# A change to a kernel

A Trainium2 kernel in raw Bass. Each change is traced through the code before it is run; then its result is given, and at the end why.

## The inputs

From the reference program:

~~~python
kernel_name = 'mk_flamingo_gated_d4_seqx_r8_20a6da'
~~~

The reference program's inputs, by name, type and shape:

~~~text
x: float32 [4, 256, 256]
ctx_1024: float32 [4, 256, 128]
fside_BxS2xS2_0: float32 [4, 256, 256]
g_xattn: float32 [4]
g_ffn: float32 [4]
L0_xattn_Wq: float32 [128, 128]
L0_xattn_bq: float32 [128]
L0_xattn_Wk: float32 [128, 128]
L0_xattn_bk: float32 [128]
L0_ffn_gate_W_packed: int32 [2048, 128]
L0_ffn_gate_scales: float32 [2048, 8]
L0_ffn_up_W_packed: int32 [2048, 128]
L0_ffn_up_scales: float32 [2048, 8]
L0_ffn_down_W_packed: int32 [256, 1024]
L0_ffn_down_scales: float32 [256, 64]
L1_ffn_Wr: float32 [16, 256]
L1_ffn_bias: float32 [16]
L1_ffn_Wg: float32 [16, 256, 128]
L1_ffn_Wu: float32 [16, 256, 128]
L1_ffn_Wd: float32 [16, 128, 256]
L1_ffn_sWg: float32 [256, 128]
L1_ffn_sWu: float32 [256, 128]
L1_ffn_sWd: float32 [128, 256]
L2_xattn_Wq: float32 [256, 256]
L2_xattn_bq: float32 [256]
L2_xattn_Wk: float32 [128, 256]
L2_xattn_bk: float32 [256]
L2_xattn_Wv: float32 [128, 256]
L2_xattn_bv: float32 [256]
L2_xattn_Wkv_dca: float32 [128, 512]
L2_xattn_bkv_dca: float32 [512]
L2_xattn_qn_w: float32 [16]
L2_xattn_qn_b: float32 [16]
L2_xattn_kn_w: float32 [16]
L2_xattn_kn_b: float32 [16]
L2_xattn_kn_dca_w: float32 [16]
L2_xattn_kn_dca_b: float32 [16]
L2_xattn_Wo: float32 [256, 256]
L2_xattn_bo: float32 [256]
L2_ffn_ln_w: float32 [256]
L2_ffn_ln_b: float32 [256]
L2_ffn_W1: float32 [1024, 256]
L2_ffn_b1: float32 [1024]
L2_ffn_W2: float32 [256, 1024]
L2_ffn_b2: float32 [256]
L3_xattn_in_proj_w: float32 [256, 128]
L3_xattn_conv_w: float32 [256, 1, 4]
L3_xattn_conv_b: float32 [256]
L3_xattn_x_proj_w: float32 [40, 256]
L3_xattn_dt_proj_w: float32 [256, 8]
L3_xattn_dt_proj_b: float32 [256]
L3_xattn_A_log: float32 [256, 16]
L3_xattn_D: float32 [256]
L3_ffn_gate_w: float32 [8, 256]
L3_ffn_gate_proj: float32 [8, 176, 256]
L3_ffn_up_proj: float32 [8, 176, 256]
L3_ffn_down_proj: float32 [8, 256, 176]
~~~

## The kernel

This version passes the check below. Parts that the changes do not touch are left out, as marked.

~~~python
from contextlib import ExitStack
import concourse.bass as bass
from concourse import mybir
P = 128
B, S, D, C = 4, 256, 256, 128
T = B * S
NT = T // P
KD = D // P
HALF = T // 2
TPH = HALF // P
LN_EPS = 1e-5
ROUND = 12582912.0
ALU = mybir.AluOpType
ACT = mybir.ActivationFunctionType
AX = mybir.AxisListType
# ... lines 16 to 25 left out
        self.eng, self.sem, self.n = eng, sem, 0
    def mark(self, ins):
        ins.then_inc(self.sem, 1)
        self.n += 1
    def settle(self):
        self.eng.wait_ge(self.sem, self.n)
    def link(self, ins):
        self.mark(ins)
        self.settle()
def build(nc, a, out):
    with ExitStack() as ctx:
        def sb(name, shape, dt=F32):
            return ctx.enter_context(nc.sbuf_tensor(name, shape, dt))
        s_out = ctx.enter_context(nc.semaphore("out_stored"))
        held = []
        def sem(name):
            held.append(nc.alloc_semaphore(name=name))
            return held[-1]
# ... lines 44 to 49 left out
        ps = ctx.enter_context(nc.psum_tensor("ps", [P, 8, 512], F32))
# ... lines 51 to 53 left out
        hT = sb("hT", [P, KD, T])
        ctxT = sb("ctxT", [P, T])
# ... lines 56 to 70 left out
        regA = sb("regA", [P, 12288])
        g8 = sb("g8", [P, 8])
        rt3, rt7 = sb("rt3", [P, KD, 16]), sb("rt7", [P, KD, 8])
# ... lines 74 to 79 stand in the diff
        high = ExitStack()
        regC = high.enter_context(nc.sbuf_tensor("regC", [P, WORDS_C], F32, side="right"))
        class Arena:
            def __init__(self, *regs):
                self.regs = [[r, 0, r.shape[1]] for r in regs]
            def take(self, shape, dt=F32):
                n = 1
                for s in shape:
                    n *= s
                words = n if dt in (F32, I32, U32) else (n + 1) // 2
                words = (words + 7) // 8 * 8
                for r in self.regs:
                    if r[1] + words <= r[2]:
                        v = r[0][:, r[1]:r[1] + (n if dt in (F32, I32, U32) else n // 2)]
                        r[1] += words
                        break
                else:
                    raise ValueError(f"arena full for {shape}: {[(q[1], q[2]) for q in self.regs]}")
                if dt != F32:
                    v = v.bitcast(dt)
                if len(shape) > 1:
                    names = "abcde"[:len(shape)]
                    v = v.rearrange(f"p ({' '.join(names)}) -> p {' '.join(names)}",
                                    **{k: s for k, s in zip(names[1:], shape[1:])})
                return v
# ... lines 105 to 109 left out
        def norm_on_vector(dve, v, s_var, s_sd, s_h, interleave=False, src=x, dst=h):
# ... lines 111 to 129 left out
        def turn_on_tensor(pe, src, bank0, s_src, src_at, s_turned, dst_psum=None, idn=None, after=None):
# ... lines 131 to 141 left out
        def turned(bank, pt=None):
# ... lines 143 to 273 left out
        NST, DTR, TAPS = 16, 8, 4
# ... lines 275 to 277 left out
        cw = arS.take([KD, TAPS + 3])
# ... lines 279 to 288 left out
        def stage1():
# ... lines 290 to 328 left out
            with nc.Block("stage1") as block:
# ... lines 330 to 392 left out
                    def row(g, j):
                        hf, n = divmod(g, NST)
                        if g == 0:
                            pe.wait_ge(s_max, KD)
                        else:
                            pe.wait_ge((s_bu, s_hc)[j], g)
                        r = j * NST + n
                        nc.tensor.matmul(ps[:, 6 + j, :], selb[0:3 * NBC, r:r + 1].broadcast_to([3 * NBC, P]),
                                         bcs[0:3 * NBC, hf * HALF:(hf + 1) * HALF],
                                         start=True, stop=True).then_inc((s_b, s_c)[j], 1)
# ... lines 403 to 472 left out
                def _(dve):
# ... lines 474 to 530 left out
                    def scan_group(g):
# ... lines 532 to 546 left out
                        for k in range(KD):
                            ins = nc.vector.tensor_tensor(hc[:, g % 2, k, :], hs[:, k, :], ps[:, 7, :], ALU.mult)
# ... lines 549 to 836 left out
        s_w3, s_w7 = (ctx.enter_context(nc.semaphore(n)) for n in ("w3_loaded", "w7_loaded"))
        NE3, NE7, F7 = 16, 8, 176
        KD_SLOTS = 2 * T
        NC3 = NE3 + 1
        UW3, NB3 = 4 * P + D, (KD_SLOTS + NE3 * (P - 1)) // P
        W3 = regB[:, 0:NC3 * UW3]
# ... lines 843 to 914 left out
        def turn_w5(pe, wq5, s_wq, s_wqT):
# ... lines 916 to 921 left out
            for k in range(FF // P):
                for o in range(KD):
                    c0 = (k % 4) * D + o * P
# ... lines 925 to 927 left out
        def keep_w5(act, s_wqT):
            act.wait_ge(s_wqT, 1)
# ... lines 930 to 935 stand in the diff
            fsize = [min(P, F - i * P) for i in range(FT)]
            GU = 2 * F
            DOWN = KD * GU
            NG, NY = 4, 4
            NR = 2 * NT
            lg, ex = ar.take([NT, E]), ar.take([NT, E])
            top, idx, idf, wk = ar.take([NT, 8]), ar.take([NT, 8], U32), ar.take([NT, 2]), ar.take([NT, 2])
            col = ar.take([3, NT])
            oh = ar.take([2, NT, E])
            both = ar.take([NT, E], BF16)
# ... lines 946 to 959 left out
            xg = ar.take([NG, D])
# ... lines 961 to 964 left out
            yk = ar.take([2, NT, D])
# ... lines 966 to 971 stand in the diff
                 "var sd h hTp hT v lg ein exp hrow unit both rank tokr ohr inv eb rid "
                 "xTp xT gu sil itm iTp iT y yo x").split())
            s_got = [sem(f"{tag}_got{i}") for i in range(NG)]
            s_st = [sem(f"{tag}_stored{i}") for i in range(NY)]
# ... lines 976 to 990 stand in the diff
                    if store:
# ... lines 992 to 994 left out
                                         x[:, hf * TPH:(hf + 1) * TPH, :]).then_inc(s_out, 16)
# ... lines 996 to 1001 stand in the diff
                        if b >= NG:
                            pool.wait_ge(s_xTp, b - NG + 1)
                        nc.gpsimd.indirect_dma_start(xg[:, b % NG, :], None, h_rows,
                                                     bass.IndirectOffsetOnAxis(rowid[:, b:b + 1], 0)).then_inc(s_got[b % NG], 16)
# ... lines 1006 to 1015 left out
                def _(act):
# ... lines 1017 to 1036 left out
                    for i in range(NB + 1):
                        if i < NB:
# ... lines 1039 to 1047 stand in the diff
                    turn_on_tensor(pe, h, 2, s_h, lambda t: t + 1, s_hTp)
                    pe.wait_ge(s_hT, NT // 2)
# ... lines 1050 to 1057 left out
                    flat = both.rearrange("p t e -> p (t e)")
# ... lines 1059 to 1111 left out
                    for i in range(NB + NS + 3):
# ... lines 1113 to 1118 left out
                            gate_up(i - 1, at[i - 1])
                        if 2 <= i <= NB + NS + 1:
# ... lines 1121 to 1126 stand in the diff
                def _(dve):
                    v = Steps(dve, s_v)
                    norm_on_vector(dve, v, s_var, s_sd, s_h)
# ... lines 1130 to 1135 stand in the diff
                        v.link(nc.vector.tensor_tensor(lg, psl, bias[:, :].unsqueeze(1).broadcast_to([P, NT, E]), ALU.add))
                        v.link(nc.vector.tensor_reduce(col[:, 0, :], lg, AX.X, ALU.max))
                        nc.vector.tensor_tensor(lg, lg, over(col[:, 0, :]), ALU.subtract).then_inc(s_ein, 1)
# ... lines 1139 to 1191 left out
                    for k in range(2):
                        o = slice(k * NT, (k + 1) * NT)
                        ins = nc.vector.tensor_tensor(tokr[:, o, 1, :], ohb[:, o, :],
# ... lines 1195 to 1230 left out
                    for i in range(1, NB + NS + 3):
# ... lines 1232 to 1235 left out
                        if i >= 3:
                            if i - 3 < NB:
                                keep_rows(i - 3)
                            else:
# ... lines 1240 to 1246 stand in the diff
                        v.link(nc.vector.scalar_tensor_tensor(x[:, t, :], yk[:, 0, t, :], wk[:, t, 0:1], x[:, t, :],
                                                              ALU.mult, ALU.add))
# ... lines 1249 to 1326 stand in the diff
                            sp.wait_ge(s_lhc, g - 1)
                        for j in range(2):
                            sp.dma_start(rows_l[:, g % 2, j, :], bc_rows[j * NST + n, HALF:T].partition_broadcast(P)
# ... lines 1330 to 1377 stand in the diff
                        pool.wait_ge(s_lhc, g + 1)
                        if g >= 1:
                            pool.wait_ge(s_ly, 16 * g)
                        nc.gpsimd.dma_start(yssm[:, :, HALF:T], hcl[:, g % 2], accum_op=ALU.add).then_inc(s_ly, 16)
                    pool.wait_ge(s_ly, 16 * NLATE)
# ... lines 1383 to 1416 stand in the diff
                            act.wait_ge(s_pv, NH // 2 * (b - 1))
                        dst = (k4T, q4T, q4T)[i]
                        blks = slice(hf * NBLK // 2, (hf + 1) * NBLK // 2)
                        nc.scalar.copy(flat(dst[:, b % 2, blks]), flat(ps[:, 2 * hf:2 * hf + 2, :])).then_inc(s_Te, 1)
# ... lines 1421 to 1425 left out
                    def evacuate_values(j):
                        act.wait_ge(s_pv, j + 1)
                        if j >= 2:
                            act.wait_ge(s_pt, j - 1)
                        nc.scalar.copy(pvT[0:VW, j % 2, :], ps[0:VW, 6 + j % 2, :]).then_inc(s_pe, 1)
                    def late_decays(g):
# ... lines 1432 to 1438 stand in the diff
                            src = dt_late[:, k, :].rearrange("p (b l) -> p b l", b=2)[:, :, 1:S]
                            nc.scalar.activation(dAl[:, g % 2, k, :, 1:S], src, ACT.Exp,
                                                 scale=alog_late[:, k, n:n + 1]).then_inc(s_ldA, 1)
# ... lines 1442 to 1459 left out
                    for i in range(4):
                        act.wait_ge(s_oP, i + 1)
# ... lines 1462 to 1493 stand in the diff
                            for t in range(2):
                                c0 = (blk % 2) * S + t * P
                                m = nc.tensor.transpose(ps[:, blk // 2, c0:c0 + P],
                                                        flat(src[:, b % 2, t])[:, blk * P:(blk + 1) * P], ident[:, :])
                        m.then_inc(s_T, 1)
                    def maximum_scores(b, g):
# ... lines 1500 to 1502 left out
                        for i in range(4):
                            hd = h0 + i
# ... lines 1505 to 1509 left out
                    def prepare(b, slot):
# ... lines 1511 to 1519 left out
                        elif MAX0 <= slot < MAX0 + 8:
                            if slot == MAX0:
                                pe.wait_ge(s_Te, 6 * b + 4)
                            maximum_scores(b, slot - MAX0)
                        elif slot == TM:
                            pe.wait_ge(s_qm, b + 1)
# ... lines 1526 to 1531 stand in the diff
                            pe.wait_ge(s_p, n - 1)
                        r = slice(HC * (hd % 2), HC * (hd % 2) + KA)
# ... lines 1534 to 1537 left out
                        m.then_inc(s_s2, 1)
                    def values(n):
# ... lines 1540 to 1547 stand in the diff
                            m = nc.tensor.matmul(ps[0:VW, 6 + j % 2, (n % 2) * S:(n % 2 + 1) * S], vaug[:, 2 * b + kt, hd, :],
                                                 prob[:, n % 4, kt * S:(kt + 1) * S], start=kt == 0, stop=kt == 1)
                        if n % 2:
                            m.then_inc(s_pv, 1)
                    def turn_values(j):
                        pe.wait_ge(s_pe, j + 1)
                        for i in range(4):
# ... lines 1555 to 1562 stand in the diff
                            if b >= 0:
                                if n + 1 < NHB and slot + 1 < NH:
                                    scores(n + 1)
                                values(n)
                                if n >= 2 and n % 2 == 0:
# ... lines 1568 to 1577 stand in the diff
                        for k in range(KD):
                            m = nc.tensor.matmul(ps[:, 4 + t // 2, (t % 2) * D:(t % 2 + 1) * D], hT[:, k, t * P:(t + 1) * P],
                                                 wo[:, k, :], start=k == 0, stop=k == KD - 1)
                        if t % 2:
                            m.then_inc(s_fin, 1)
                @block.vector
# ... lines 1584 to 1624 stand in the diff
                        for src, pad, lo, his, s_done in (
                                (kview, kpad, HD, (0, 2 * HD), s_kp), (groups(q), qpad, 2 * HD, (0, HD), s_qp))[which:which + 1]:
                            dst = pad[:, b % 2].rearrange("p t g d -> p (t g) d").bitcast(F32R)
                            sv = src[:, 2 * b * NH:2 * (b + 1) * NH, :]
                            for c0 in his:
                                v.mark(nc.vector.tensor_copy(dst[:, :, c0:c0 + HD], sv))
                            v.settle()
                            nc.vector.tensor_tensor(dst[:, :, lo:lo + HD], sv, dst[:, :, 0:HD].bitcast(F32),
                                                    ALU.subtract).then_inc(s_done, 1)
                    def maxima(b, g):
# ... lines 1635 to 1637 left out
                        dst = nm[:, b % 2, t, h0:h0 + 4, :].rearrange("p (c j) d -> p j c d", j=2)
# ... lines 1639 to 1658 left out
                    def late_step(g, step):
                        wide = lambda j: rows_l[:, g % 2, j, :].unsqueeze(1).broadcast_to([P, KD, HALF])
# ... lines 1661 to 1675 left out
                        else:
# ... lines 1677 to 1687 stand in the diff
                            n = b * NH + slot
# ... lines 1689 to 1694 left out
                            if n in late_at:
# ... lines 1696 to 1702 stand in the diff
                            if b + 2 < B and step == 1:
                                affine_heads(b + 2)
                            if b + 2 < B and step == 2 and b >= 0:
                                dve.wait_ge(s_T, 3 * (b + 1))
                            if b + 2 < B and step in ((2, 3) if b >= 0 else (1,)):
# ... lines 1708 to 1713 stand in the diff
                        v.link(nc.vector.tensor_tensor(q[:, 2 * i:2 * i + 2, :], ps[:, 4 + i, :].rearrange("p (t n) -> p t n", t=2),
                                                       bo.unsqueeze(1).broadcast_to([P, 2, D]), ALU.add))
# ... lines 1716 to 1863 left out
        with (nc.sbuf_tensor("k4T", [P, 2, NBLK, S], F32R) as k4T,
              nc.sbuf_tensor("q4T", [P, 2, NBLK, S], F32R) as q4T,
              nc.sbuf_tensor("regD", [P, WORDS_B - 4 * NBLK * S], F32) as regD):
            stage4(k4T, q4T, regD)
        regB = low.enter_context(nc.sbuf_tensor("regB2", [P, WORDS_B], F32))
# ... lines 1869 to 1943 left out
~~~

## The check

Each version is built for the chip and then run in the instruction-level simulator with its race detector on. The run must end, and the outputs must be finite and agree with the reference within bounds. A version can fail by a data race, a semaphore race, a deadlock, NaN or inf, wrong values, a read of memory that it has not written, or a refusal by the build. The simulator fills memory that was never written with NaN and refuses most reads of bytes that still belong to an earlier tile. The race detector takes semaphore waits and drains, with what follows from them, as order. Queue order serves between TensorE's matmuls and transposes, except in the row-tile case below; on another engine it does not order a compute instruction's write after an earlier compute instruction's read, whatever the distance. It also counts as data races, when nothing orders them, two engines on one PSUM bank and 32-partition quadrant, reads included; two matmuls from different row tiles of one tiling mode into one bank and quadrant; and two Pool instructions in which different Q7 cores both read or both write the same 16 partitions, the cores being counted from each operand's start partition. A wait on an engine's compute instruction covers its earlier compute instructions. Most reads of SBUF or PSUM bytes last written under another tensor's name are refused, padding included.

## Change 1, to the kernel above

~~~diff
--- before.py
+++ after.py
@@ -74,6 +74,8 @@
         h_rows = nc.dram_tensor("h_rows", (T, D), F32).ap()
         y_rows = nc.dram_tensor("y_rows", (31 * P, D), F32).ap()
         bias3 = sb("bias3", [P, 16])
+        qn, kn, mask = sb("qn", [P, 2, 16]), sb("kn", [P, 2, 2, 16]), sb("mask4", [P, 2, 2])
+        bvc = sb("bvc", [P, 2, KD])
         WORDS_B = WORDS_C = 13056
         low = ExitStack()
         regB = low.enter_context(nc.sbuf_tensor("regB", [P, WORDS_B], F32))
@@ -930,6 +932,67 @@
             nc.scalar.copy(W1q[:, :, :], psb[:, 2:4, 0:FF])
             act.wait_ge(s_wqT, 2)
             nc.scalar.copy(W2q[:, :, :].rearrange("p (b k) n -> p b (k n)", b=2), psb[:, 4:6, 0:FF])
+        s_w4 = ctx.enter_context(nc.semaphore("w4_loaded"))
+        NH, HD, NDCA = 16, 16, 16
+        HPAD, EPS4 = 2 * HD, 1e-6
+        NMAIN = S - NDCA
+        NG4 = 2 * NH
+        kv = regC[:, 0:NT * D].rearrange("p (t n) -> p t n", t=NT)
+        HELD4 = 4688
+        REST_C = slice(NT * D, WORDS_C - HELD4)
+        held4 = Arena(regC[:, WORDS_C - HELD4:])
+        wkv4, bkv4 = held4.take([2, 2 * D]), held4.take([2, 2 * D])
+        wq4 = held4.take([3, D])
+        bq4 = wq4[:, 2, :]
+        wk4 = held4.take([2, D])
+        ctxm, ctxd = held4.take([B, P]), held4.take([B, P])
+        mean4 = held4.take([3, 3 * NH])
+        st4, dev4 = held4.take([2, NG4]), held4.take([B, NG4])
+        LOADS4 = 12 + 16
+        heads = lambda w: w.rearrange("p t (g d) -> p (t g) d", d=HD)
+        keys_of = lambda w: w.rearrange("p t (g d) -> p (t g) d", d=HPAD)[:, :, 0:HD]
+        def load_w4(sp):
+            row = lambda nm, n: a[nm].partition_broadcast(n)
+            for dst, src in ((wkv4[:, 0, :], a["q4_wkv"]), (wkv4[:, 1, :], a["q4_wdca"]), (wq4[:, 0:2, :], a["q4_wq"]),
+                             (bkv4[:, 0, :], row("q4_bkv", P)), (bkv4[0:NMAIN - P, 1, :], row("q4_bkv", NMAIN - P)),
+                             (bkv4[NMAIN - P:P, 1, :], row("q4_bdca", NDCA)), (bq4, row("q4_bq", P)),
+                             (mask[:, :, :], a["q4_mask"]), (qn[:, :, :], row("q4_qn", P)), (kn[:, 0], row("q4_kn", P)),
+                             (kn[0:NMAIN - P, 1], row("q4_kn", NMAIN - P)), (kn[NMAIN - P:P, 1], row("q4_kd", NDCA))):
+                sp.dma_start(dst, src).then_inc(s_w4, 16)
+        def load_bv4(sp):
+            for j, nm in enumerate(("q4_bkv", "q4_bdca")):
+                cols = a[nm].rearrange("(k g two d) -> two g d k", k=KD, two=2, d=HD)[1]
+                for g in range(P // HD):
+                    sp.dma_start(bvc[g * HD:(g + 1) * HD, j, :], cols[g], allow_slow_non_contiguous=True).then_inc(s_w4, 16)
+        def split_context(pool, s_ctx):
+            c = ctxT[:, :].rearrange("p (b two n) -> p b two n", two=2, n=P)[:, :, 1, :]
+            nc.gpsimd.tensor_copy(ctxm[:, :, 0:NMAIN - P], c[:, :, 0:NMAIN - P]).then_inc(s_ctx, 1)
+            nc.gpsimd.memset(ctxm[:, :, NMAIN - P:P], 0.0).then_inc(s_ctx, 1)
+            nc.gpsimd.memset(ctxd[:, :, 0:NMAIN - P], 0.0).then_inc(s_ctx, 1)
+            nc.gpsimd.tensor_copy(ctxd[:, :, NMAIN - P:P], c[:, :, NMAIN - P:P]).then_inc(s_ctx, 1)
+        def center_weights(dve, v, s_cw):
+            dve.wait_ge(s_w4, 16 * LOADS4)
+            parts = ((keys_of(wkv4), heads(wk4)), (keys_of(bkv4), keys_of(bkv4)), (heads(wq4), heads(wq4)))
+            for i, (w, _) in enumerate(parts):
+                v.mark(nc.vector.tensor_reduce(mean4[:, i, 0:w.shape[1]], w, AX.X, ALU.add))
+            v.settle()
+            for i, (w, _) in enumerate(parts):
+                m = mean4[:, i, 0:w.shape[1]]
+                v.mark(nc.vector.tensor_scalar(m, m, 1.0 / HD, None, ALU.mult))
+            v.settle()
+            for i, (w, dst) in enumerate(parts):
+                n = w.shape[1]
+                nc.vector.tensor_tensor(dst, w, mean4[:, i, 0:n].unsqueeze(2).broadcast_to([P, n, HD]),
+                                        ALU.subtract).then_inc(s_cw, 1)
+        def project_keys(pe, b, s_k4):
+            for j in range(2):
+                o = ps[:, 6 + b % 2, j * D:(j + 1) * D]
+                if j == 0:
+                    m = nc.tensor.matmul(o, ctxT[:, 2 * b * P:(2 * b + 1) * P], wk4[:, 0, :], start=True, stop=True)
+                else:
+                    nc.tensor.matmul(o, ctxm[:, b, :], wk4[:, 0, :], start=True, stop=False)
+                    m = nc.tensor.matmul(o, ctxd[:, b, :], wk4[:, 1, :], start=False, stop=True)
+            m.then_inc(s_k4, 1)
         def sparse_moe(tag, E, F, NB, W, WE, router, gate_col, s_weights, loads, ar, shared=False, bias=None,
                        with_w5=False, store=False):
             FT = -(-F // P)
@@ -966,6 +1029,9 @@
             if with_w5:
                 raw5, wq5, tmp5, am5 = ar.take([2, KD * FF]), ar.take([2, KD * FF], BF16), ar.take([QW]), ar.take([3, QW // BLK])
                 s_wq, s_wqT = sem(f"{tag}_wq"), sem(f"{tag}_wqT")
+                s_ctx, s_cw, s_k4, s_k4e, s_k4b, s_k4q, s_k4v, s_k4s = (
+                    sem(f"{tag}_keys_" + n) for n in "ctx cw mm kept bias sq var root".split())
+                sq4 = xg.rearrange("p n d -> p (n d)").rearrange("p (n d) -> p n d", n=2)
             NS = NT if shared else 0
             (s_var, s_sd, s_h, s_hTp, s_hT, s_v, s_lg, s_ein, s_exp, s_hrow, s_unit, s_both, s_rank, s_tokr, s_ohr, s_inv, s_eb, s_rid,
              s_xTp, s_xT, s_gu, s_sil, s_itm, s_iTp, s_iT, s_y, s_yo, s_x) = (sem(f"{tag}_" + n) for n in (
@@ -976,15 +1042,19 @@
             s_yk = [sem(f"{tag}_yk{i}") for i in range(NT)]
             over = lambda v: v.unsqueeze(2).broadcast_to([P, NT, E])
             xrows = out.rearrange("b (h p) d -> p (b h) d", p=P)
+            KEYS_AT = [NB + 1 + 2 * b for b in range(B)]
             with nc.Block(tag) as block:
                 @block.sync
                 def _(sp):
                     if with_w5:
+                        load_w4(sp)
                         load_w5(sp, raw5)
                     for i in range(2):
                         sp.wait_ge(s_h, NT // 2 * (i + 1))
                         sp.dma_start(h_rows.rearrange("(t p) d -> p t d", p=P)[:, i * NT // 2:(i + 1) * NT // 2, :],
                                      h[:, i * NT // 2:(i + 1) * NT // 2, :]).then_inc(s_hrow, 16)
+                    if with_w5:
+                        load_bv4(sp)
                     for b in range(NB):
                         sp.wait_ge(s_yo, b + 1)
                         sp.dma_start(y_rows[b * P:(b + 1) * P, :], yo[:, b % NY, :]).then_inc(s_st[b % NY], 16)
@@ -996,6 +1066,8 @@
                         sp.wait_ge(s_out, 32)
                 @block.gpsimd
                 def _(pool):
+                    if with_w5:
+                        split_context(pool, s_ctx)
                     pool.wait_ge(s_hrow, 32)
                     pool.wait_ge(s_rid, 1)
                     for b in range(NB):
@@ -1039,9 +1111,25 @@
                             keep_x(i)
                         if i >= 1:
                             silu(i - 1)
+                    def keep_keys(b):
+                        act.wait_ge(s_k4, b + 1)
+                        nc.scalar.copy(kv[:, 2 * b:2 * b + 2, :].rearrange("p t n -> p (t n)"),
+                                       ps[:, 6 + b % 2, :]).then_inc(s_k4e, 1)
                     for u in range(NB, NB + NS):
                         silu(u)
+                        if with_w5 and u - 2 in KEYS_AT:
+                            keep_keys(KEYS_AT.index(u - 2))
                     if with_w5:
+                        keep_keys(B - 1)
+                        for b in range(B):
+                            act.wait_ge(s_k4b, b + 1)
+                            if b >= 2:
+                                act.wait_ge(s_k4v, b - 1)
+                            nc.scalar.activation(sq4[:, b % 2, :], kv[:, 2 * b:2 * b + 2, :].rearrange("p t n -> p (t n)"),
+                                                 ACT.Square).then_inc(s_k4q, 1)
+                        for b in range(B):
+                            act.wait_ge(s_k4v, b + 1)
+                            nc.scalar.activation(dev4[:, b, :], dev4[:, b, :], ACT.Sqrt).then_inc(s_k4s, 1)
                         keep_w5(act, s_wqT)
                 @block.tensor
                 def _(pe):
@@ -1121,6 +1209,15 @@
                             turn_hidden(i - 2)
                         if i >= 3:
                             down(i - 3, at[i - 3])
+                        if with_w5 and i - 3 in KEYS_AT:
+                            b = KEYS_AT.index(i - 3)
+                            if b == 0:
+                                pe.wait_ge(s_ctx, 4)
+                                pe.wait_ge(s_cw, 3)
+                                pe.wait_ge(s_yo, NB)
+                            elif b >= 2:
+                                pe.wait_ge(s_k4e, b - 1)
+                            project_keys(pe, b, s_k4)
                     if with_w5:
                         turn_w5(pe, wq5, s_wq, s_wqT)
                 @block.vector
@@ -1130,6 +1227,8 @@
                     nc.vector.tensor_scalar(tri[:, :], iota[:, :], pcol[:, 0:1], None, ALU.is_gt).then_inc(s_unit, 1)
                     nc.vector.memset(ones[:, :], 1.0).then_inc(s_unit, 1)
                     nc.vector.memset(unit, 1.0).then_inc(s_unit, 1)
+                    if with_w5:
+                        center_weights(dve, v, s_cw)
                     dve.wait_ge(s_lg, 1)
                     psl = ps[:, 6, 0:NT * E].rearrange("p (t e) -> p t e", e=E)
                     if shared:
@@ -1240,7 +1339,33 @@
                                 add_shared(i - 3)
                         if with_w5:
                             quantize_w5(dve, v, i, raw5, wq5, tmp5, am5, s_wq)
+                    def key_biases(b):
+                        dve.wait_ge(s_k4e, b + 1)
+                        k_ = heads(kv[:, 2 * b:2 * b + 2, :])
+                        nc.vector.tensor_tensor(k_, k_, keys_of(bkv4), ALU.add).then_inc(s_k4b, 1)
+                    def key_variances(b):
+                        dve.wait_ge(s_k4q, b + 1)
+                        v.link(nc.vector.tensor_reduce(st4[:, b % 2, :], sq4[:, b % 2, :].rearrange("p (g d) -> p g d", d=HD),
+                                                       AX.X, ALU.add))
+                        nc.vector.tensor_scalar(dev4[:, b, :], st4[:, b % 2, :], 1.0 / HD, EPS4, ALU.mult,
+                                                ALU.add).then_inc(s_k4v, 1)
+                    def scale_keys(b):
+                        dve.wait_ge(s_k4s, b + 1)
+                        dve.wait_ge(s_k4q, b + 1)
+                        v.link(nc.vector.reciprocal(dev4[:, b, :], dev4[:, b, :]))
+                        k_ = heads(kv[:, 2 * b:2 * b + 2, :])
+                        v.link(nc.vector.tensor_tensor(k_, k_, dev4[:, b, :].unsqueeze(2).broadcast_to([P, NG4, HD]), ALU.mult))
+                    def affine_keys(b):
+                        k_ = kv[:, 2 * b:2 * b + 2, :].rearrange("p t (g d) -> p t g d", d=HD)
+                        for row, op in ((0, ALU.mult), (1, ALU.add)):
+                            v.link(nc.vector.tensor_tensor(k_, k_, kn[:, :, row, :].unsqueeze(2).broadcast_to([P, 2, NH, HD]), op))
                     for t in range(NT):
+                        if with_w5:
+                            for step in (key_biases, key_variances, scale_keys)[t // 2:t // 2 + 1]:
+                                step(2 * (t % 2))
+                                step(2 * (t % 2) + 1)
+                            if t == NT - 2:
+                                affine_keys(0)
                         dve.wait_ge(s_yk[t], 32)
                         if shared:
                             dve.wait_ge(s_x, t + 1)
@@ -1249,78 +1374,56 @@
                         nc.vector.scalar_tensor_tensor(x[:, t, :], yk[:, 1, t, :], wk[:, t, 1:2], x[:, t, :],
                                                        ALU.mult, ALU.add).then_inc(s_x, 1)
         def stage3():
-            sparse_moe("stage3", NE3, P, NB3, W3, UW3, rt3, 5, s_w3, 7, Arena(regA, regC), shared=True, bias=bias3,
+            sparse_moe("stage3", NE3, P, NB3, W3, UW3, rt3, 5, s_w3, 7, Arena(regA, regC[:, REST_C]), shared=True, bias=bias3,
                        with_w5=True)
-        NH, HD, NDCA = 16, 16, 16
-        HPAD = 2 * HD
-        SCALE4, EPS4 = HD ** -0.5, 1e-6
-        NMAIN = S - NDCA
+        SCALE4 = HD ** -0.5
         VW = 2 * (HD + 1)
         HC, KS, KA = 64, 3 * HD, 3 * HD + 4
         HPB = P // HC
         NBLK = NH // HPB
         def stage4(k4T, q4T, regD):
-            ar = Arena(regA, regD, regC)
+            ar = Arena(regA, regD, regC[:, NT * D:WORDS_C - 7 * T])
             qpad, kpad = ar.take([2, 2, NH, HC]), ar.take([2, 2, NH, HC])
-            kv = ar.take([NT, 2 * D])
             q = ar.take([NT, D])
             NG = 2 * NH
-            late = ar.take([7 * T])
+            late = regC[:, WORDS_C - 7 * T:]
             dAl = late[:, 0:2 * T].rearrange("p (r k b l) -> p r k b l", r=2, k=KD, b=2)
             rows_l = late[:, 2 * T:4 * T].rearrange("p (r j n) -> p r j n", r=2, j=2)
             dBl = late[:, 4 * T:5 * T].rearrange("p (k n) -> p k n", k=KD)
             hcl = late[:, 5 * T:7 * T].rearrange("p (r k n) -> p r k n", r=2, k=KD)
-            early = Arena(late)
+            early = Arena(late[:, 0:7 * T - HELD4])
             sq = early.take([2, NG * HD])
             vaug = ar.take([NT, NH, VW])
             prob = ar.take([4, 2 * S])
-            wq, wkv, wdca, wo = early.take([KD, D]), early.take([2 * D]), early.take([2 * D]), ar.take([KD, D])
-            ctxm, ctxd = early.take([B, P]), early.take([B, P])
-            bkv = early.take([2, 2 * D])
-            bq, bo = early.take([D]), ar.take([D])
-            qn, kn = ar.take([2, HD]), ar.take([2, 2, HD])
-            mask = ar.take([2, 2])
-            st = early.take([3, 2, NG])
-            dev = ar.take([B, 2, NG])
+            wo, bo = ar.take([KD, D]), ar.take([D])
+            st = early.take([2, NG])
+            dev = ar.take([B, NG])
             rz = ar.take([8])
             pvT = ar.take([2, 2 * S])
             nm = ar.take([2, 2, NH, 2])
             o = h
             part = cnt1[:, :].rearrange("p (c d) -> p c d", d=HD)
-            (s_var, s_sd, s_h, s_hTp, s_hT, s_wk, s_w, s_v, s_q, s_qe, s_kv, s_kve, s_kb, s_qv, s_qs, s_sqi, s_sq, s_kp, s_qp, s_T, s_Te,
-             s_s1, s_mx, s_qm, s_s2, s_p, s_pv, s_pe, s_pt, s_o, s_oP, s_oT, s_fin, s_ctx, s_va) = (
-                sem("s4_" + n) for n in ("var sd h hTp hT wk w v q qe kv kve kb qv qs sqi sq kp qp T Te s1 mx qm s2 p pv pe pt o oP oT "
-                                         "fin ctx va").split())
+            (s_var, s_sd, s_h, s_hTp, s_hT, s_bo, s_w, s_v, s_q, s_qe, s_vmm, s_vp, s_qv, s_qs, s_sq, s_kp, s_qp, s_T, s_Te,
+             s_s1, s_mx, s_qm, s_s2, s_p, s_pv, s_pe, s_pt, s_o, s_oP, s_oT, s_fin, s_va) = (
+                sem("s4_" + n) for n in ("var sd h hTp hT bo w v q qe vmm vp qv qs sq kp qp T Te s1 mx qm s2 p pv pe pt o oP oT "
+                                         "fin va").split())
             s_lrow = [sem(f"s4_late_rows{i}") for i in range(2)]
             s_ldA, s_lbu, s_lscan, s_lhc, s_ly, s_lzero = (sem("s4_late_" + n) for n in "dA bu scan hc y zero".split())
             groups = lambda w: w.rearrange("p t (g d) -> p (t g) d", d=HD)
-            kview = kv.rearrange("p t (g d) -> p (t g) d", d=HPAD)[:, :, 0:HD]
+            kview = groups(kv)
             wide = lambda c: c.unsqueeze(2).broadcast_to([P, NG, HD])
             NHB = B * NH
-            NSET, NVB = 2 + 8 + 4, 4
+            NSET, NVB = 1 + 2 + 8 + 4, 3
             TK, TQ, MAX0, TM = 0, 2, 4, 13
             def flat(v):
                 return v.rearrange("p a b -> p (a b)")
             with nc.Block("stage4") as block:
                 @block.sync
                 def _(sp):
-                    sp.dma_start(wkv, a["q4_wkv"]).then_inc(s_wk, 16)
-                    sp.dma_start(wdca, a["q4_wdca"]).then_inc(s_wk, 16)
-                    sp.dma_start(mask, a["q4_mask"]).then_inc(s_w, 16)
-                    sp.dma_start(wq, a["q4_wq"]).then_inc(s_w, 16)
-                    row = lambda nm: a[nm].partition_broadcast(P)
-                    sp.dma_start(bkv[:, 0, :], row("q4_bkv")).then_inc(s_w, 16)
-                    sp.dma_start(bkv[0:NMAIN - P, 1, :], a["q4_bkv"].partition_broadcast(NMAIN - P)).then_inc(s_w, 16)
-                    sp.dma_start(bkv[NMAIN - P:P, 1, :], a["q4_bdca"].partition_broadcast(NDCA)).then_inc(s_w, 16)
-                    sp.dma_start(bq, row("q4_bq")).then_inc(s_w, 16)
-                    sp.dma_start(bo, row("q4_bo")).then_inc(s_w, 16)
-                    sp.dma_start(qn, row("q4_qn")).then_inc(s_w, 16)
-                    sp.dma_start(kn[:, 0], row("q4_kn")).then_inc(s_w, 16)
-                    sp.dma_start(kn[0:NMAIN - P, 1], a["q4_kn"].partition_broadcast(NMAIN - P)).then_inc(s_w, 16)
-                    sp.dma_start(kn[NMAIN - P:P, 1], a["q4_kd"].partition_broadcast(NDCA)).then_inc(s_w, 16)
+                    sp.dma_start(bo, a["q4_bo"].partition_broadcast(P)).then_inc(s_w, 16)
                     sp.dma_start(wo, a["q4_wo"]).then_inc(s_w, 16)
                     sp.wait_ge(s_qs, B)
-                    sp.wait_ge(s_kb, 3 * B)
+                    sp.wait_ge(s_vp, NVB * B)
                     for g in range(NLATE):
                         n = NST - NLATE + g
                         if g >= 2:
@@ -1330,48 +1433,20 @@
                                          ).then_inc(s_lrow[g % 2], 16)
                 @block.gpsimd
                 def _(pool):
-                    c = ctxT[:, :].rearrange("p (b two n) -> p b two n", two=2, n=P)[:, :, 1, :]
-                    nc.gpsimd.tensor_copy(ctxm[:, :, 0:NMAIN - P], c[:, :, 0:NMAIN - P]).then_inc(s_ctx, 1)
-                    nc.gpsimd.memset(ctxm[:, :, NMAIN - P:P], 0.0).then_inc(s_ctx, 1)
-                    nc.gpsimd.memset(ctxd[:, :, 0:NMAIN - P], 0.0).then_inc(s_ctx, 1)
-                    nc.gpsimd.tensor_copy(ctxd[:, :, NMAIN - P:P], c[:, :, NMAIN - P:P]).then_inc(s_ctx, 1)
+                    nc.gpsimd.memset(vaug[:, 0::2, :, HD + 1:2 * HD + 1], 0.0).then_inc(s_va, 1)
                     for v_ in (qpad, kpad):
                         nc.gpsimd.memset(v_.rearrange("p a t g d -> p (a t g) d")[:, :, KS:HC], 0.0).then_inc(s_va, 1)
-                    pool.wait_ge(s_va, 2)
-                    pool.wait_ge(s_w, 16 * 12)
+                    pool.wait_ge(s_va, 3)
                     for t in range(2):
                         for j in range(4):
                             ones = kpad[:, :, t, :, KS + j]
                             nc.gpsimd.tensor_scalar(ones, ones, mask[:, t, j % 2:j % 2 + 1], None, ALU.add).then_inc(s_va, 1)
-                    pool.wait_ge(s_va, 10)
+                    pool.wait_ge(s_va, 11)
                     for par in range(2):
                         for j in range(2):
                             c0 = j * (HD + 1) + HD
                             ones = kpad[:, 0, par, :, KS + j].unsqueeze(1).broadcast_to([P, NT // 2, NH])
                             nc.gpsimd.tensor_copy(vaug[:, par::2, :, c0], ones).then_inc(s_va, 1)
-                    def add_biases(b):
-                        for t in (2 * b, 2 * b + 1):
-                            pool.wait_ge(s_kve, t + 1)
-                            nc.gpsimd.tensor_tensor(kv[:, t, :], kv[:, t, :], bkv[:, t % 2, :], ALU.add).then_inc(s_kb, 1)
-                        pool.wait_ge(s_qe, b + 1)
-                        nc.gpsimd.tensor_tensor(q[:, 2 * b:2 * b + 2, :], q[:, 2 * b:2 * b + 2, :],
-                                                bq.unsqueeze(1).broadcast_to([P, 2, D]), ALU.add).then_inc(s_kb, 1)
-                    def place_values(b):
-                        pool.wait_ge(s_kb, 3 * (b + 1))
-                        for t in (2 * b, 2 * b + 1):
-                            for j in range(2):
-                                mk = mask[:, t % 2, j:j + 1]
-                                src = kv[:, t, :].rearrange("p (g d) -> p g d", d=HPAD)[:, :, HD:HPAD]
-                                c0 = j * (HD + 1)
-                                nc.gpsimd.tensor_scalar(vaug[:, t, :, c0:c0 + HD], src, mk, None,
-                                                        ALU.mult).then_inc(s_va, 1)
-                    add_biases(0)
-                    add_biases(1)
-                    place_values(0)
-                    add_biases(2)
-                    add_biases(3)
-                    for b in range(1, B):
-                        place_values(b)
                     pool.wait_ge(s_qs, B)
                     nc.gpsimd.memset(dAl[:, :, :, :, 0:1].rearrange("p r k b l -> p (r k b) l"), 0.0).then_inc(s_lzero, 1)
                     for g in range(NLATE):
@@ -1383,34 +1458,31 @@
                 @block.scalar
                 def _(act):
                     norm_on_scalar(act, s_var, s_sd)
-                    def keep_kv(t):
-                        act.wait_ge(s_kv, t + 1)
-                        nc.scalar.copy(kv[:, t, :], ps[:, t % 4, :]).then_inc(s_kve, 1)
-                    def keep_q(b):
-                        act.wait_ge(s_q, b + 1)
-                        nc.scalar.copy(flat(q[:, 2 * b:2 * b + 2, :]), ps[:, 4 + b, :]).then_inc(s_qe, 1)
+                    def keep_values(b):
+                        act.wait_ge(s_vmm, b + 1)
+                        for t in (2 * b, 2 * b + 1):
+                            src = ps[:, b, (t % 2) * D:(t % 2 + 1) * D].rearrange("p (g d) -> p g d", d=HD)
+                            for j in range(1 + t % 2):
+                                c0 = j * (HD + 1)
+                                nc.scalar.activation(vaug[:, t, :, c0:c0 + HD], src, ACT.Copy,
+                                                     scale=mask[:, t % 2, j:j + 1]).then_inc(s_vp, 1)
                     def squares(b):
-                        act.wait_ge(s_sqi, 2 * b + 2)
-                        for i, src in enumerate((kview, groups(q))):
-                            nc.scalar.activation(sq[:, i, :].rearrange("p (g d) -> p g d", d=HD),
-                                                 src[:, NG * b:NG * (b + 1), :], ACT.Square).then_inc(s_sq, 1)
+                        act.wait_ge(s_qe, b + 1)
+                        if b >= 2:
+                            act.wait_ge(s_qv, b - 1)
+                        nc.scalar.activation(sq[:, b % 2, :], flat(q[:, 2 * b:2 * b + 2, :]), ACT.Square).then_inc(s_sq, 1)
                     def roots(b):
                         act.wait_ge(s_qv, b + 1)
-                        nc.scalar.activation(dev[:, b], st[:, 0], ACT.Sqrt).then_inc(s_qs, 1)
-                    keep_kv(0)
-                    keep_kv(1)
+                        nc.scalar.activation(dev[:, b], st[:, b % 2], ACT.Sqrt).then_inc(s_qs, 1)
+                    keep_values(0)
+                    keep_values(1)
                     for i in range(NT // 2):
                         act.wait_ge(s_hTp, i + 1)
                         nc.scalar.copy(hT[:, :, i * 2 * P:(i + 1) * 2 * P], turned(4 + i)).then_inc(s_hT, 1)
-                        if i == 0:
-                            keep_q(0)
-                    for b in range(1, B):
-                        keep_kv(2 * b)
-                        keep_kv(2 * b + 1)
-                        keep_q(b)
-                        if b == 1:
-                            squares(0)
-                            roots(0)
+                    squares(0)
+                    keep_values(2)
+                    keep_values(3)
+                    roots(0)
                     def evacuate(b, i, hf):
                         act.wait_ge(s_T, 3 * b + i + 1)
                         if i == 0 and b >= 2:
@@ -1432,7 +1504,6 @@
                         n = NST - NLATE + g
                         if g == 0:
                             act.wait_ge(s_qs, B)
-                            act.wait_ge(s_kb, 3 * B)
                         if g >= 2:
                             act.wait_ge(s_lscan, g - 1)
                         for k in range(KD):
@@ -1462,32 +1533,38 @@
                         nc.scalar.copy(hT[:, :, i * 2 * P:(i + 1) * 2 * P], turned(i)).then_inc(s_oT, 1)
                 @block.tensor
                 def _(pe):
-                    def project_kv(t):
-                        if t >= 4:
-                            pe.wait_ge(s_kve, t - 3)
-                        if t % 2 == 0:
-                            m = nc.tensor.matmul(ps[:, t % 4, :], ctxT[:, t * P:(t + 1) * P], wkv, start=True, stop=True)
-                        else:
-                            nc.tensor.matmul(ps[:, t % 4, :], ctxm[:, t // 2, :], wkv, start=True, stop=False)
-                            m = nc.tensor.matmul(ps[:, t % 4, :], ctxd[:, t // 2, :], wdca, start=False, stop=True)
-                        m.then_inc(s_kv, 1)
+                    def project_v(b):
+                        vcols = lambda i: wkv4[:, i, :].rearrange("p (g d) -> p g d", d=HPAD)[:, :, HD:HPAD]
+                        for t in (2 * b, 2 * b + 1):
+                            o_ = ps[:, b, (t % 2) * D:(t % 2 + 1) * D]
+                            if t % 2 == 0:
+                                m = nc.tensor.matmul(o_, ctxT[:, t * P:(t + 1) * P], vcols(0), start=True, stop=True)
+                            else:
+                                nc.tensor.matmul(o_, ctxm[:, b, :], vcols(0), start=True, stop=False)
+                                m = nc.tensor.matmul(o_, ctxd[:, b, :], vcols(1), start=False, stop=True)
+                        m.then_inc(s_vmm, 1)
                     def project_q(b):
                         pe.wait_ge(s_hT, b + 1)
                         for t in (2 * b, 2 * b + 1):
                             for k in range(KD):
                                 m = nc.tensor.matmul(ps[:, 4 + b, (t % 2) * D:(t % 2 + 1) * D],
-                                                     hT[:, k, t * P:(t + 1) * P], wq[:, k, :], start=k == 0, stop=k == KD - 1)
+                                                     hT[:, k, t * P:(t + 1) * P], wq4[:, k, :], start=k == 0, stop=k == KD - 1)
                         m.then_inc(s_q, 1)
-                    pe.wait_ge(s_wk, 32)
-                    project_kv(0)
-                    pe.wait_ge(s_ctx, 4)
-                    project_kv(1)
+                    def project_value_bias():
+                        pe.wait_ge(s_w, 32)
+                        pe.wait_ge(s_Te, 6 * B)
+                        for j in range(2):
+                            for k in range(KD):
+                                m = nc.tensor.matmul(ps[:, 0, 0:D], bvc[:, j, k:k + 1].broadcast_to([P, P]), wo[:, k, :],
+                                                     start=j == 0 and k == 0, stop=j == 1 and k == KD - 1)
+                        m.then_inc(s_bo, 1)
+                    project_v(0)
+                    project_v(1)
                     turn_on_tensor(pe, h, 4, s_h, lambda t: t + 1, s_hTp)
-                    pe.wait_ge(s_w, 16 * 12)
                     project_q(0)
+                    project_v(2)
+                    project_v(3)
                     for b in range(1, B):
-                        project_kv(2 * b)
-                        project_kv(2 * b + 1)
                         project_q(b)
                     def turn_heads(src, b):
                         for blk in range(NBLK):
@@ -1526,6 +1603,8 @@
                             turn_heads(qpad, b)
                     def scores(n):
                         b, hd = divmod(n, NH)
+                        if n == 0:
+                            pe.wait_ge(s_qe, B)
                         if hd == 0:
                             pe.wait_ge(s_Te, 6 * b + 6)
                         if n >= 2:
@@ -1540,8 +1619,8 @@
                         b, hd = divmod(n, NH)
                         j = n // 2
                         pe.wait_ge(s_p, n + 1)
-                        if hd == 0:
-                            pe.wait_ge(s_va, NSET + NVB * (b + 1))
+                        if n == 0:
+                            pe.wait_ge(s_va, NSET)
                         if n % 2 == 0 and j >= 2:
                             pe.wait_ge(s_o, j - 1)
                         for kt in range(2):
@@ -1555,8 +1634,7 @@
                             m = nc.tensor.transpose(ps[:, 6 + j % 2, i * VW:(i + 1) * VW],
                                                     pvT[0:VW, j % 2, i * P:(i + 1) * P], ident[0:VW, 0:VW])
                         m.then_inc(s_pt, 1)
-                    pe.wait_ge(s_kve, NT)
-                    pe.wait_ge(s_qe, 4)
+                    pe.wait_ge(s_vp, NVB * B)
                     for b in range(-1, B):
                         for slot in range(NH):
                             n = b * NH + slot
@@ -1568,10 +1646,13 @@
                                     turn_values(n // 2 - 1)
                             if b + 1 < B:
                                 prepare(b + 1, slot)
+                            elif slot == 2:
+                                project_value_bias()
                         if b + 1 < B:
                             scores((b + 1) * NH)
                     turn_values(NHB // 2 - 1)
                     pe.wait_ge(s_o, NHB // 2)
+                    pe.wait_ge(s_bo, 2)
                     turn_on_tensor(pe, o, 0, None, None, s_oP)
                     pe.wait_ge(s_oT, 4)
                     for t in range(NT):
@@ -1584,41 +1665,32 @@
                 def _(dve):
                     v = Steps(dve, s_v)
                     norm_on_vector(dve, v, s_var, s_sd, s_h)
-                    dve.wait_ge(s_w, 16 * 12)
                     dve.wait_ge(s_va, NSET)
-                    def both(b):
-                        return [(i, src[:, NG * b:NG * (b + 1), :]) for i, src in enumerate((kview, groups(q)))]
-                    def center_heads(b):
-                        dve.wait_ge(s_kb, 3 * (b + 1))
-                        if b >= 1:
-                            dve.wait_ge(s_qv, b)
-                        for i, src in both(b):
-                            v.mark(nc.vector.tensor_reduce(st[:, 1, i, :], src, AX.X, ALU.add))
-                        v.settle()
-                        v.link(nc.vector.tensor_scalar(st[:, 2], st[:, 1], 1.0 / HD, None, ALU.mult))
-                        for i, src in both(b):
-                            nc.vector.tensor_tensor(src, src, wide(st[:, 2, i, :]), ALU.subtract).then_inc(s_sqi, 1)
+                    def queries(b):
+                        return groups(q)[:, NG * b:NG * (b + 1), :]
+                    def keep_queries(b):
+                        dve.wait_ge(s_q, b + 1)
+                        nc.vector.tensor_tensor(q[:, 2 * b:2 * b + 2, :], ps[:, 4 + b, :].rearrange("p (t n) -> p t n", t=2),
+                                                bq4.unsqueeze(1).broadcast_to([P, 2, D]), ALU.add).then_inc(s_qe, 1)
                     def variances(b):
-                        dve.wait_ge(s_sq, 2 * b + 2)
-                        v.link(nc.vector.tensor_reduce(st[:, 1].rearrange("p a g -> p (a g)"),
-                                                       sq.rearrange("p a (g d) -> p (a g) d", d=HD), AX.X, ALU.add))
-                        if b >= 1:
-                            dve.wait_ge(s_qs, b)
-                        nc.vector.tensor_scalar(st[:, 0], st[:, 1], 1.0 / HD, EPS4, ALU.mult, ALU.add).then_inc(s_qv, 1)
+                        dve.wait_ge(s_sq, b + 1)
+                        if b >= 2:
+                            dve.wait_ge(s_qs, b - 1)
+                        v.link(nc.vector.tensor_reduce(st[:, b % 2], sq[:, b % 2].rearrange("p (g d) -> p g d", d=HD),
+                                                       AX.X, ALU.add))
+                        nc.vector.tensor_scalar(st[:, b % 2], st[:, b % 2], 1.0 / HD, EPS4, ALU.mult, ALU.add).then_inc(s_qv, 1)
                     def scale_heads(b):
                         dve.wait_ge(s_qs, b + 1)
-                        dve.wait_ge(s_sqi, 2 * b + 2)
+                        dve.wait_ge(s_qe, b + 1)
                         v.link(nc.vector.reciprocal(dev[:, b], dev[:, b]))
-                        for i, src in both(b):
-                            v.mark(nc.vector.tensor_tensor(src, src, wide(dev[:, b, i, :]), ALU.mult))
-                        v.settle()
+                        v.link(nc.vector.tensor_tensor(queries(b), queries(b), wide(dev[:, b]), ALU.mult))
                     def affine_heads(b):
-                        keys = kv[:, 2 * b:2 * b + 2, :].rearrange("p t (g d) -> p t g d", d=HPAD)[:, :, :, 0:HD]
-                        queries = both(b)[1][1]
+                        keys = kv[:, 2 * b:2 * b + 2, :].rearrange("p t (g d) -> p t g d", d=HD)
                         for row, op in ((0, ALU.mult), (1, ALU.add)):
-                            v.mark(nc.vector.tensor_tensor(keys, keys, kn[:, :, row, :].unsqueeze(2)
-                                                           .broadcast_to([P, 2, NH, HD]), op))
-                            v.mark(nc.vector.tensor_tensor(queries, queries, qn[:, row, :].unsqueeze(1)
+                            if b >= 1:
+                                v.mark(nc.vector.tensor_tensor(keys, keys, kn[:, :, row, :].unsqueeze(2)
+                                                               .broadcast_to([P, 2, NH, HD]), op))
+                            v.mark(nc.vector.tensor_tensor(queries(b), queries(b), qn[:, row, :].unsqueeze(1)
                                                            .broadcast_to([P, NG, HD]), op))
                             v.settle()
                     def pads(b, which):
@@ -1677,11 +1749,11 @@
                             dve.wait_ge(s_lscan, g + 1)
                             nc.vector.tensor_tensor(hcl[:, g % 2], hcl[:, g % 2], wide(1), ALU.mult).then_inc(s_lhc, 1)
                     late_at = {head: (g, step) for g, at in enumerate(LATE) for step, head in enumerate(at)}
-                    center_heads(0)
+                    pads(0, 0)
+                    keep_queries(0)
                     variances(0)
                     scale_heads(0)
                     affine_heads(0)
-                    pads(0, 0)
                     pads(0, 1)
                     for b in range(-1, B):
                         for slot in range(NH):
@@ -1696,7 +1768,7 @@
                                 late_step(*late_at[n])
                             if b == -1 and slot in (0, 1, 12, 13, 14, 15):
                                 c = 1 + max(0, slot - 10) // 2
-                                (center_heads, variances)[slot % 2](c)
+                                (keep_queries, variances)[slot % 2](c)
                             step = slot - (12 if b >= 0 else 2)
                             if b + 2 < B and step == 0:
                                 scale_heads(b + 2)
@@ -1708,6 +1780,9 @@
                                 for which in ((step - 2,) if b >= 0 else (0, 1)):
                                     pads(b + 2, which)
                     normalize(NHB // 2 - 1)
+                    dve.wait_ge(s_bo, 1)
+                    v.link(nc.vector.tensor_tensor(bo, ps[:, 0, 0:D], bo, ALU.add))
+                    dve.sem_inc(s_bo, 1)
                     for i in range(4):
                         dve.wait_ge(s_fin, i + 1)
                         xb = x[:, 2 * i:2 * i + 2, :]
~~~

### Trace

1. Hunks in order.
- New persistent `qn`, `kn`, `mask`, `bvc`.
- Views of `regC`: `kv` at words 0..2048, `REST_C`, held weights at the top. Helpers `load_w4`, `load_bv4`, `split_context`, `center_weights`, `project_keys` (banks 6, 7).
- Stage 3: eight semaphores, `sq4` over `xg`, `KEYS_AT`; new sync, Pool, ScalarE, TensorE and VectorE work.
- Stage 4: key projection removed, values to banks 0..3, queries to 4..7, `late` fixed, value bias through `s_bo`, new counts of `s_va`, `s_vp`, `s_qe`.

2. Held space. 1024 (`wkv4`) + 1024 (`bkv4`) + 768 (`wq4`) + 512 (`wk4`) + 512 + 512 (`ctxm`, `ctxd`) + 144 + 64 + 128 = 4688 = `HELD4`. `kv` needs 8*256 = 2048. REST_C is 2048..8368, disjoint from both. Stage 3's arena shrinks to 12288 + 6320 words; several takes are left out, so its total cannot be formed.

3. Stage 4 space. `regD` = 13056 - 4*8*256 = 4864. `regA`: `qpad` 4096, `kpad` 4096, `q` 2048, later `prob` 2048, exactly 12288. `regD`: `vaug` 4352, `wo` 512, exactly 4864. `bo`, `dev`, `rz`, `pvT`, `nm` need 256+128+8+1024+128 of the 3840 words in `regC[:, 2048:5888]`. `early` takes 1024 + 64 of 2480. All fit.

4. Loads. `load_w4` has 12 entries and `load_bv4` has 2*8 = 16; `LOADS4` = 28, and the only wait is for 448, the full sum. Can that wait stall? `load_bv4` follows waits for `s_h` 4 and 8; VectorE runs `norm_on_vector(..., s_h)` before `center_weights`. No cycle there.

5. Centering. `keys_of(wkv4)` gives 32 groups of 16, as does `heads(wk4)`; `heads(wq4)` gives 48, the width of `mean4`. Each step settles before the next. Subtracting the mean from weight columns and bias equals centering the projected head. `bkv4` is read by `key_biases` after `s_k4e`, which follows `s_k4`, which follows `pe.wait_ge(s_cw, 3)`.

6. Key matmuls. `KEYS_AT` = NB+1, +3, +5, +7; i-3 ends at NB+NS-1 = NB+7, so all four run. The j=1 `start=True` clears the bank's bits, but columns 0:256 are already finished and receive no addition. Bank 6 is reused at b=2 after `s_k4e` 1; b=3 waits for 2. Do shared-expert `down` or `turn_hidden` use banks 6 and 7? `pe.wait_ge(s_yo, NB)` covers the routed outputs; the banks of the shared ones are in lines left out, so this is not resolved.

7. ScalarE against TensorE. `keep_keys(0)` comes after `silu(NB+3)`; TensorE issues key product 0 at i=NB+4, after `gate_up(NB+3)`. At b=2 (i=NB+8) TensorE needs `keep_keys(0)`, already behind `silu(NB+3)`. The last copy is outside the loop. No circular wait in the printed lines.

8. Tail of stage 3. t=0,1 biases for b=0..3; t=2,3 variances; t=4,5 scaling; t=6 affine of b=0. Square b=2 waits `s_k4v` 1, met at t=2. Is `st4[:, 0]` overwritten at b=2 while the b=0 tensor_scalar still reads? `dve.wait_ge(s_k4q, 3)` follows the square, which waited `s_k4v` 1, given by that tensor_scalar. Ordered. `sq4` lies on `xg`: ScalarE's `keep_x` is past all transposes of `xg`. In-place scaling waits `s_k4q`, so the squares have read `kv`.

9. Stage 4 Pool. `s_va`: 1 + 2 = 3, + 8 = 11, + 4 = 15 = `NSET` (1+2+8+4). The mask was loaded in stage 3. `vaug` coverage: even tiles get 0..15 from ScalarE, 17..32 zero, 16 and 33 ones; odd tiles get both value halves. All 34 columns are written. Zero in the even second half requires `mask[:,0,1]` = 0; with NDCA=16 keys all in the last partitions of the odd tile, this holds by layout.

10. Values. `keep_values(b)` increments 1+2 = 3 = `NVB`; TensorE waits 12 before turning heads in banks 0..3, closing the old reads. `vcols` is a [P,16,16] strided moving operand for 256 output columns: 256 elements, one bank, fp32. `ACT.Copy` with a [P,1] scale fits the engine's affine form.

11. Queries. `project_q(b)` writes bank 4+b after `s_hT` b+1. `keep_queries(2)` and `(3)` run at slots 12 and 14 of b=-1, while `maximum_scores(0)` runs at slots 4..11. Could it overwrite bank 6 or 7? Values use 6+j%2 while the next batch's maxima run, heads turn in 0..3, and the maxima wait for `s_Te` 6b+4, the evacuation of 0..3; this points to 0..3. `scores(0)` waits `s_qe` 4 before taking its bank, so values follow too.

12. `sq`, `st` parity. `squares(2)` waits `s_qv` 1; `variances(2)` waits `s_sq` 3 and `s_qs` 1, so root 0 has read `st[:,0]`. Affine skips keys only for b=0, done in stage 3. `pads(0,0)` takes finished keys; `groups(kv)` gives 32 groups per batch.

13. `late` over held bytes. `rows_l` (late 2048..4096) covers `wkv4` at 2480; sync waits `s_vp` 12 and `s_qs` 4, so value matmuls are done. `dAl` covers `sq` and `st` only; its writers wait `s_qs` 4. `dBl` and `hcl` cover `wq4`, `wk4`, `ctxm`: queries ended before `s_qs` 4 and values before `s_vp`; the lines that write `dBl` are left out, but its rows come through sync's waits.

14. Value bias. `bvc[g*16+d, j, k]` matches output row k*128+g*16+d of `wo`. Broadcasting gives the same sum in every partition, right when each softmax sums to one and the two outputs are added; `normalize` is left out. TensorE waits `s_w` 32 (two loads) and `s_Te` 24 before bank 0. VectorE waits `s_bo` 1, which only TensorE can give; `v.link` completes before `dve.sem_inc`; TensorE waits 2 before the `o` turn reuses bank 0. One increment from each engine, none ambiguous. The `bo` load is covered through TensorE's wait.

15. Weighing. No fault follows from printed lines. The riskiest new access is the key product into banks 6 and 7, closed for routed rows by `pe.wait_ge(s_yo, NB)`; the remaining doubts are the shared-expert banks, the stage 3 arena total and the combination inside `normalize`. The forecast is a pass.

Verdict before the run: it passes the check (chance of passing: 77 in 100).

### Result

The version passed the check. It also gave the right result on a Trainium2 chip.

## Why change 1 passed

A near version deadlocked:

~~~text
DeadlockException: Deadlock detected!
simulate(): machine quiescent with 6 timeline(s) still parked — deadlock:
  Core 0: PE waits for DVE, DVE waits for ACT, ACT waits for PE.
  Core 0: PE is stuck at I-3878 (EventSemaphore, just before kernel.py:1182): stage3_itm (Sem228) is 33 and must be >= 34. DVE I-4508 (TensorTensor, kernel.py:1309) would add 1, but comes 1 instruction after I-4507, where DVE is stuck; 5 more instructions would add to it.
[cut]
~~~

From that version to this one:

~~~diff
--- before.py
+++ after.py
@@ -1112,12 +1112,14 @@
                         if i >= 1:
                             silu(i - 1)
+                    def keep_keys(b):
+                        act.wait_ge(s_k4, b + 1)
+                        nc.scalar.copy(kv[:, 2 * b:2 * b + 2, :].rearrange("p t n -> p (t n)"),
+                                       ps[:, 6 + b % 2, :]).then_inc(s_k4e, 1)
                     for u in range(NB, NB + NS):
                         silu(u)
-                        if with_w5 and u in KEYS_AT:
-                            b = KEYS_AT.index(u)
-                            act.wait_ge(s_k4, b + 1)
-                            nc.scalar.copy(kv[:, 2 * b:2 * b + 2, :].rearrange("p t n -> p (t n)"),
-                                           ps[:, 6 + b % 2, :]).then_inc(s_k4e, 1)
+                        if with_w5 and u - 2 in KEYS_AT:
+                            keep_keys(KEYS_AT.index(u - 2))
                     if with_w5:
+                        keep_keys(B - 1)
                         for b in range(B):
                             act.wait_ge(s_k4b, b + 1)
~~~

The order of key copies against the shared experts' `silu` on ScalarE could most easily break. `NB3` = (2048 + 2032)//128 = 31, so `KEYS_AT` = 32, 34, 36, 38. TensorE issues key product 0 at i = 35, after `turn_hidden(33)`, which needs `stage3_itm` 34 and so `silu(33)`.

The near version copied under `if with_w5 and u in KEYS_AT:`. After `silu(32)`, ScalarE waited for `s_k4` 1, behind that turn in TensorE's queue. The message fits: `stage3_itm` is 33 and must be >= 34, with PE waiting for DVE, DVE for ACT and ACT for PE. That ACT sits at `act.wait_ge(s_k4, b + 1)` is likely, since its line is cut.

Now `if with_w5 and u - 2 in KEYS_AT:` puts copy 0 after `silu(34)`, so `silu(33)` is already issued. Copy 1 follows `silu(36)`, while product 1 at i = 37 needs only `silu(35)`. Product 2 at i = 39 needs copy 0 and `silu(37)`; copy 2 follows `silu(38)`. Product 3 at i = 41 needs copy 1, and `keep_keys(B - 1)` stands after the loop. The rule comes from the code and the message: an in-order engine must not wait for a product queued behind work that needs its own later instruction.

The trace in hindsight. Step 7 decided it: it places `keep_keys(0)` after `silu(NB+3)` and product 0 at i=NB+4, and both recount correctly as 34 and 35. It did not name the `turn_hidden(33)` wait that makes a copy two trips earlier deadlock, so its closure is thinner than the real risk. One detail of step 9 is false: column 33 of an even tile of `vaug` is not ones; columns 16 and 33 are copies of `kpad[:, 0, par, :, KS + j]`, which holds zero plus `mask[:, par, j]`, so column 33 of an even tile is zero wherever `mask[:,0,1]` is. The result settles step 6's open banks, step 2's unsummed stage 3 arena and step 14's unseen `normalize`. Step 9's zero in `mask[:,0,1]` was a guess; step 11's banks for the maxima and step 13's writers of `dBl` rested on left-out lines.

To carry over. When work is threaded into a software-pipelined loop across engines, compare for each trip the consumer engine's last issued item with the item that the producer's queue needs before the new product, including turns of older blocks.
